# A change to a kernel

A Trainium2 kernel in raw Bass. Each change is traced through the code before it is run; then its result is given, and at the end why.

## The inputs

The reference program's inputs, by name, type and shape:

~~~text
L0_attn_z: float32 [4, 1024, 256]
L0_attn_ln_scale: float32 [256]
L0_attn_ln_bias: float32 [256]
L0_attn_w_qkv: float32 [256, 768]
L0_attn_w_proj: float32 [256, 256]
L0_attn_b_proj: float32 [256]
L0_ffn_index_b: int32 [512]
L0_ffn_index_t: int32 [512]
L0_ffn_sw1: float32 [128, 256]
L0_ffn_sb1: float32 [128]
L0_ffn_sw2: float32 [128, 256]
L0_ffn_sb2: float32 [128]
L0_ffn_sw3: float32 [256, 128]
L0_ffn_sb3: float32 [256]
L0_ffn_s_ln_g: float32 [128]
L0_ffn_s_ln_b: float32 [128]
L0_ffn_sg_w: float32 [1, 256]
L0_ffn_sg_b: float32 [1]
L0_ffn_eg_w: float32 [8, 256]
L0_ffn_eg_b: float32 [8]
L0_ffn_exp_bias: float32 [8]
L0_ffn_ew1: float32 [8, 128, 256]
L0_ffn_eb1: float32 [8, 128]
L0_ffn_ew2: float32 [8, 128, 256]
L0_ffn_eb2: float32 [8, 128]
L0_ffn_ew3: float32 [8, 256, 128]
L0_ffn_eb3: float32 [8, 256]
L0_ffn_sel_ln_g: float32 [128]
L0_ffn_sel_ln_b: float32 [128]
~~~

## The kernel

This version passes the check below. Parts that the changes do not touch are left out, as marked.

~~~python
from contextlib import ExitStack
import concourse.bass as bass
from concourse import mybir
P = 128
B, N, D = 4, 1024, 256
H, HD = 16, 16
E, F = 8, 128
M = 512
NT = N // P
KD = D // P
EPS = 1e-5
GH = 4
G = H // GH
HALF = 512
NH = N // HALF
HU = G * NH
QT = HALF // P
NPART = 6
KR = NPART * HD
KM = KR + 2
VS = HD + 1
VW = 32
MT = M // P
K_PARTS = [0, 1, 2, 0, 1, 0]
Q_PARTS = [0, 0, 0, 1, 1, 2]
SL = HU * NT
NS = B * SL
LEAD = 12
SLOTS = NS + LEAD + 3
def ring_order():
    at = {-1: [("z", 0, i) for i in range(4)] + [("qk", 0, c, h) for c in range(2) for h in range(NH)]
          + [("v", 0, i) for i in range(4)]}
    for t in range(SLOTS):
        w, tau = divmod(t, SL)
        e = t - LEAD
        fill = []
        if w < B and tau in (2, 3, 5, 6):
            fill.append(("qk", w, 2 + (tau - 2) // 3, (tau - 2) % 3))
        if w + 1 < B and 8 <= tau < 12:
            fill.append(("z", w + 1, tau - 8))
        if 1 <= w < B and 17 <= tau < 21:
            fill.append(("a", w - 1, tau - 17))
        if 1 <= w < B and 22 <= tau < 26:
            fill.append(("p", w - 1, tau - 22))
        if w + 1 < B and 27 <= tau < 31:
            fill.append(("v", w + 1, tau - 27))
        if 1 <= w < B and 36 <= tau < 40:
            fill.append(("x", w - 1, tau - 36))
        if 1 <= w < B and tau in (41, 42, 43, 46):
            fill.append(("h", w - 1, (41, 42, 43, 46).index(tau)))
        if w + 1 < B and tau in (44, 45, 47, 48):
            fill.append(("qk", w + 1, (tau - 44) // 3, (tau - 44) % 3))
        if 1 <= w < B and 55 <= tau < 57:
            fill.append(("u", w - 1, tau - 55))
        if 1 <= w < B and 58 <= tau < 62:
            fill.append(("w", w - 1, tau - 58))
        row = []
        if t < NS:
            row += [("max", t, 0), ("max", t, 1)]
        row += fill
        if t < NS:
            row += [("max", t, 2), ("max", t, 3)]
        if t % 8 == 1 and 0 <= t // 8 - 1 < B * HU:
            row.append(("mt", t // 8 - 1))
        if e >= 0 and e % 8 == 2 and 0 <= e // 8 - 1 < B * HU:
            row.append(("ot", e // 8 - 1))
        at[t] = row
    last = B - 1
    at[SLOTS] = ([("a", last, i) for i in range(4)] + [("p", last, i) for i in range(4)]
                 + [("x", last, i) for i in range(4)] + [("h", last, i) for i in range(4)]
                 + [("u", last, i) for i in range(2)] + [("w", last, i) for i in range(4)]
                 + [("gate",)] + [("mh", i) for i in range(2)] + [("oh",)] + [("me", i) for i in range(2)]
                 + [("mw", i) for i in range(2)] + [("mo", i) for i in range(2)])
    return at
RING_AT = ring_order()
RING = [item for t in range(-1, SLOTS + 1) for item in RING_AT[t]]
R_INDEX = {item: i for i, item in enumerate(RING)}
BY_ACT = ("z", "qk", "v", "a", "x", "u")
TAKEN = {}
for _item in RING:
    _who = _item[0] in BY_ACT
    TAKEN[_item] = (_who, sum(1 for k in TAKEN if TAKEN[k][0] == _who))
X_LOADS = [("pre", 0), ("pre", 1), ("pre", 2), ("post", 0), ("pre", 3), ("post", 1), ("post", 2), ("post", 3)]
def build(nc, x, ln_params, w_q, w_k, w_v, w_proj, b_proj, index_b, index_t, sw12, sb12, sw3, sb3,
          hidden_ln, gate_w, gate_b, exp_bias, ew12, ebias12, ew3, eb3, out):
    f32, bf16, i32, u32 = mybir.dt.float32, mybir.dt.bfloat16, mybir.dt.int32, mybir.dt.uint32
    ALU, ACT, AX = mybir.AluOpType, mybir.ActivationFunctionType, mybir.AxisListType
    x1_dram = nc.dram_tensor("x1_scratch", [B * N, D], f32, kind="Internal").ap()
    x_tiles = x.rearrange("b (t p) d -> b p t d", p=P)
    out_tiles = out.rearrange("b (t p) d -> b p t d", p=P)
    x1_tiles = x1_dram.rearrange("(b t p) d -> b p t d", p=P, t=NT)
    out_rows = out.rearrange("b n d -> (b n) d")
    with ExitStack() as ctx:
        def sb(name, shape, dt=f32):
            return ctx.enter_context(nc.sbuf_tensor(name, shape, dt))
        def sem(name):
            return ctx.enter_context(nc.semaphore(name))
        x_sb = sb("x_sb", [P, NT, D])
        zn = sb("zn", [P, NT, D])
# ... lines 100 to 106 left out
        resid = sb("resid", [P, N])
        parts = sb("parts", [P, 2, 3, N], bf16)
        qp = sb("qp", [P, NH, H, HALF], bf16)
        kp = sb("kp", [P, H, N], bf16)
        vaug = sb("vaug", [P, 2, NT, VS * H + VW - VS + 1])
        prob = sb("prob", [P, 2, GH, HALF])
        oT = sb("oT", [P, 2, HALF])
        wq = sb("wq", [P, KD, D])
        wk = sb("wk", [P, KD, D])
# ... lines 116 to 133 left out
        iotai = sb("iotai", [P, E], i32)
        mx = sb("mx", [P, 2, GH * QT * 2])
        nm = sb("nm", [P, 2, GH * QT])
        mp = sb("mp", [GH * QT, 2, 2, P], bf16)
        rsum = sb("rsum", [P, QT * GH])
        st6 = sb("st6", [P, NT, 6])
        LN = ["z", "y", "x", "u", "f"]
# ... lines 141 to 170 left out
        sbuf2 = [ctx.enter_context(nc.psum_tensor(f"sc{i}", [P, 2 * HALF], f32)) for i in range(2)]
        ring = [ctx.enter_context(nc.psum_tensor(f"ring{i}", [P, HALF], f32)) for i in range(3)]
        obank = ctx.enter_context(nc.psum_tensor("obank", [P, HALF], f32))
        s_first = sem("attention_weights_loaded")
        s_const = sem("constants_loaded")
        s_made = sem("constants_made")
        s_iota = sem("iota_made")
        s_vset = sem("value_operand_preset")
# ... lines 179 to 189 left out
        s_small = sem("value_operand_zeroed")
# ... lines 191 to 195 left out
        s_third = sem("third_part")
        s_pack = [sem("keys_stacked"), sem("queries_stacked")]
        s_nm = sem("negated_maxima")
        s_m1 = sem("maxima_first_part")
# ... lines 200 to 226 left out
            (bproj[:, :], b_proj.partition_broadcast(P)),
            (wp[:, :, :], w_proj.rearrange("(k p) n -> p k n", p=P)),
            (w12[:, :, :], sw12.rearrange("(k p) n -> p k n", p=P)),
            (w3[:, 0, :], sw3),
            (wg[:, :, :], gate_w.rearrange("(k p) n -> p k n", p=P)),
            (b12[:, :], sb12.partition_broadcast(P)),
            (b3[:, :], sb3.partition_broadcast(P)),
            (bgate[:, :], gate_b.partition_broadcast(P)),
            (bexp[:, :], exp_bias.partition_broadcast(P)),
            (eb12[:, :], ebias12),
            (ebo[:, :], eb3),
            (hln[:, :], hidden_ln),
        ]
        C_FIRST = 16 * len(first_loads)
        C_ALL = 16 * len(const_loads)
        PACK = [16 * NPART, 16 * NPART * NH]
        def x_count(kind, b):
            return 16 * (X_LOADS.index((kind, b)) + 1)
        @block.sync
        def _(sp):
            def load_x(b):
                sp.dma_start(x_sb[:, :, :], x_tiles[b, :, :, :]).then_inc(s_xin, 16)
            def pack(b, c, rs):
                if rs[0] == 0:
                    sp.wait_ge(s_third, 2 * KD * b + c + 1)
                    if b > 0:
                        sp.wait_ge(s_av, SL * (b - 1) + (SL // 2 if c < 2 else SL))
                mt = c // 2
                for r in rs:
                    rows = slice(r * HD, (r + 1) * HD)
                    if c % 2 == 0:
                        sp.dma_start(kp[rows, mt * 8:mt * 8 + 8, :], parts[:, 0, K_PARTS[r], :])\
                          .then_inc(s_pack[0], 16)
                    else:
                        for qh in range(NH):
                            sp.dma_start(qp[rows, qh, mt * 8:mt * 8 + 8, :],
                                         parts[:, 1, Q_PARTS[r], qh * HALF:(qh + 1) * HALF])\
                              .then_inc(s_pack[1], 16)
            load_x(0)
            for dst, src in first_loads:
                sp.dma_start(dst, src).then_inc(s_first, 16)
            sp.dma_start(idx_in[:, 0, :], index_b.rearrange("(p c) -> p c", p=P)).then_inc(s_idxin, 16)
            sp.dma_start(idx_in[:, 1, :], index_t.rearrange("(p c) -> p c", p=P)).then_inc(s_idxin, 16)
            for dst, src in const_loads:
                sp.dma_start(dst, src).then_inc(s_const, 16)
            pack(0, 0, range(NPART))
            pack(0, 1, range(NPART))
            sp.wait_ge(s_norm["z"], 1)
            load_x(1)
            for t in range(SLOTS):
                w, tau = divmod(t, SL)
                if t % 8 == 1 and 0 <= t // 8 - 1 < B * HU:
                    u = t // 8 - 1
                    g, qh = u % HU // NH, u % NH
                    sp.wait_ge(rv_free, TAKEN["mt", u][1] + 1)
                    for j in range(2):
                        sp.dma_start(qp[KR + j:KR + j + 1, qh, g * GH:(g + 1) * GH, :],
                                     mp[:, u % 2, j, :]).then_inc(s_mrow[u % 2], 16)
                if w < B and 12 <= tau < 18:
                    pack(w, 2 + (tau - 12) // 3, range((tau - 12) % 3 * 2, (tau - 12) % 3 * 2 + 2))
                if w + 1 < B and 50 <= tau < 56:
                    pack(w + 1, (tau - 50) // 3, range((tau - 50) % 3 * 2, (tau - 50) % 3 * 2 + 2))
                if 1 <= w < B and tau == 7:
                    if w + 1 < B:
                        sp.wait_ge(s_norm["z"], w + 2)
                    else:
                        sp.wait_ge(s_x1, w - 1)
                    load_x(w - 1)
                if 1 <= w < B and tau == 32:
                    sp.wait_ge(s_x1, w)
                    sp.dma_start(x1_tiles[w - 1, :, :, :], x1[:, :, :]).then_inc(s_x1st, 16)
                if tau == 33 and w + 2 < B:
                    if w == 0:
                        sp.wait_ge(s_norm["z"], 2)
                    load_x(w + 2)
                if 2 <= w < B and tau == 4:
                    sp.wait_ge(s_res, w - 1)
# ... lines 304 to 308 left out
            sp.dma_start(out_tiles[last - 1, :, :, :], hid[:, :, :]).then_inc(s_out, 16)
            sp.wait_ge(s_av, NS)
            sp.dma_start(we12, ew12.rearrange("(k p) e f -> p k e f", p=P)).then_inc(s_we, 16)
            sp.dma_start(we3, ew3).then_inc(s_we, 16)
# ... lines 313 to 318 left out
            sp.wait_ge(s_scat, 16 * MT)
        @block.gpsimd
        def _(pool):
            nc.gpsimd.memset(vaug[:, :, :, :], 0.0).then_inc(s_small, 1)
            nc.gpsimd.memset(ident[:, :], 0.0)
            nc.gpsimd.memset(pick[:, :, :], 0.0)
            nc.gpsimd.memset(mhalf[:, :], -0.5)
            nc.gpsimd.iota(iotai[:, :], pattern=[[1, E]], base=0, channel_multiplier=0).then_inc(s_iota, 1)
            pool.wait_ge(s_iota, 1)
            nc.gpsimd.affine_select(out=ident[:, :], in_=ident[:, :], compare_op=ALU.not_equal, fill=1.0,
                                    base=0, pattern=[[-1, P]], channel_multiplier=1)
            nc.gpsimd.affine_select(out=pick[:, :, :], in_=pick[:, :, :], compare_op=ALU.not_equal, fill=1.0,
                                    base=0, pattern=[[-1, E], [0, P]], channel_multiplier=1)\
                .then_inc(s_made, 1)
            pool.wait_ge(s_made, 1)
            nc.gpsimd.memset(kp[KR:KM, :, :], 1.0).then_inc(s_made, 1)
            pool.wait_ge(s_made, 2)
            pool.wait_ge(s_small, 1)
            nc.gpsimd.memset(vaug[:, :, :, 0:VS * H].rearrange("p a t (h c) -> p (a t) h c", c=VS)[:, :, :, HD:VS],
                             1.0).then_inc(s_vset, 1)
            steps = 0
            def step(ins):
                nonlocal steps
                ins.then_inc(s_pool, 1)
                steps += 1
                pool.wait_ge(s_pool, steps)
            def rstd_of(k, n, t0, T, a):
                pool.wait_ge(s_mean[k], n + 1)
                step(nc.gpsimd.tensor_scalar(lv[k][:, t0:t0 + T], mv[k][:, t0:t0 + T, 1], 1.0, EPS, ALU.mult, ALU.add))
                nc.gpsimd.tensor_tensor(rstd[k][:, a, t0:t0 + T], lv[k][:, t0:t0 + T], mhalf[:, 0:T], ALU.pow)\
                    .then_inc(s_rstd[k], 1)
            def neg_of(k, a):
                step(nc.gpsimd.tensor_scalar(neg[k][:, a, :], mv[k][:, :, 0], -1.0, 0.0, ALU.mult, ALU.add))
            def scaled(dst, src, k, a, scale, width):
                for t in range(NT):
                    ins = nc.gpsimd.tensor_scalar(dst[:, t, 0:width], src[:, t, 0:width], neg[k][:, a, t:t + 1],
                                                  scale[:, t:t + 1], ALU.add, ALU.mult)
                return ins
            def z_chain(b):
                a = b
                pool.wait_ge(s_xin, x_count("pre", b))
                rstd_of("z", b, 0, NT, a)
                neg_of("z", a)
                pool.wait_ge(s_rstd["z"], b + 1)
                step(nc.gpsimd.tensor_tensor(rr[:, :], rstd["z"][:, a, :], rstd["z"][:, a, :], ALU.mult))
                step(nc.gpsimd.tensor_tensor(vn[:, :], rr[:, :], mv["z"][:, :, 1], ALU.mult))
                step(nc.gpsimd.tensor_scalar(lv2[:, :], vn[:, :], 1.0, EPS, ALU.mult, ALU.add))
                step(nc.gpsimd.tensor_tensor(rstd2[:, :], lv2[:, :], mhalf[:, :], ALU.pow))
                step(nc.gpsimd.tensor_tensor(r12[:, :], rstd["z"][:, a, :], rstd2[:, :], ALU.mult))
                if b >= 3:
                    pool.wait_ge(r_full, R_INDEX["x", b - 3, 3] + 1)
                scaled(zn, x_sb, "z", a, r12, D).then_inc(s_norm["z"], 1)
            def z_with_bias(b):
                a = b
                pool.wait_ge(s_xin, x_count("post", b))
                if b > 0:
                    pool.wait_ge(s_res, b)
                    pool.wait_ge(s_x1st, 16 * b)
                scaled(x1, x_sb, "z", a, rstd["z"][:, a, :], D).then_inc(s_zs, 1)
                pool.wait_ge(s_zs, b + 1)
                nc.gpsimd.tensor_tensor(x1[:, :, :], x1[:, :, :],
                                        bproj[:, :].rearrange("p (o d) -> p o d", o=1).to_broadcast([P, NT, D]),
                                        ALU.add).then_inc(s_zb, 1)
            def split(b, c):
                n = 2 * KD * b + c
                pool.wait_ge(s_resid, n + 1)
                nc.gpsimd.tensor_scalar(parts[:, c % 2, 1, :], resid[:, :], 1.0, 0.0, ALU.mult, ALU.add)\
                    .then_inc(s_second, 1)
                pool.wait_ge(s_second, n + 1)
                nc.gpsimd.tensor_tensor(parts[:, c % 2, 2, :], resid[:, :], parts[:, c % 2, 1, :],
                                        ALU.subtract).then_inc(s_third, 1)
            z_chain(0)
            split(0, 0)
            split(0, 1)
            pool.wait_ge(s_const, C_ALL)
            for t in range(SLOTS):
                w, tau = divmod(t, SL)
# ... lines 396 to 401 left out
                if 1 <= w < B and tau == 26:
                    rstd_of("y", w - 1, 0, NT, 0)
                    neg_of("y", 0)
                    pool.wait_ge(s_rstd["y"], w)
                    scaled(x1, x1, "y", 0, rstd["y"][:, 0, :], D).then_inc(s_norm["y"], 1)
                    pool.wait_ge(s_norm["y"], w)
                    nc.gpsimd.tensor_tensor(x1[:, :, :], x1[:, :, :], x_sb[:, :, :], ALU.add).then_inc(s_x1, 1)
                if 1 <= w < B and tau == 32:
                    rstd_of("x", w - 1, 0, NT, 0)
                    neg_of("x", 0)
                    pool.wait_ge(s_rstd["x"], w)
                    if w + 1 < B:
                        pool.wait_ge(r_full, R_INDEX["z", w + 1, 3] + 1)
                    scaled(zn, x1, "x", 0, rstd["x"][:, 0, :], D).then_inc(s_norm["x"], 1)
                if w + 1 < B and tau in (46, 49):
                    split(w + 1, int(tau == 49))
                if 1 <= w < B and tau == 51:
                    rstd_of("u", w - 1, 0, NT, 0)
                    neg_of("u", 0)
                    pool.wait_ge(s_rstd["u"], w)
                    scaled(act, act, "u", 0, rstd["u"][:, 0, :], F).then_inc(s_norm["u"], 1)
                if 1 <= w < B and tau == 63:
                    rstd_of("f", w - 1, 0, NT, 0)
                    neg_of("f", 0)
                    pool.wait_ge(s_rstd["f"], w)
                    scaled(hid, hid, "f", 0, rstd["f"][:, 0, :], D).then_inc(s_norm["f"], 1)
                    pool.wait_ge(s_norm["f"], w)
                    nc.gpsimd.tensor_tensor(hid[:, :, :], hid[:, :, :], x1[:, :, :], ALU.add).then_inc(s_res, 1)
            z_with_bias(B - 1)
            for k in ("y", "x", "u", "f"):
                rstd_of(k, B - 1, 0, NT, 0)
            pool.wait_ge(s_x1st, 16 * B)
            pool.wait_ge(s_res, B)
            pool.wait_ge(s_idx, 7)
            for c in range(MT):
                nc.gpsimd.indirect_dma_start(x1[:, c, :], None, x1_dram,
# ... lines 438 to 442 left out
            rstd_of("f", B, 0, MT, 0)
            pool.wait_ge(s_out, 16 * B)
            pool.wait_ge(s_res, B + 1)
            for c in range(MT):
                nc.gpsimd.indirect_dma_start(out_rows,
                                             bass.IndirectOffsetOnAxis(ap=idx[:, c:c + 1].bitcast(u32), axis=0),
                                             hid[:, c, :], None).then_inc(s_scat, 16)
            pool.wait_ge(s_scat, 16 * MT)
        @block.scalar
        def _(sc):
            def take_r(*key):
                sc.wait_ge(r_full, R_INDEX[key] + 1)
                return ring[R_INDEX[key] % 3]
            def evac_T(dst, key, i, scale=1.0, bias=0.0):
                kk, h = i // NH, i % NH
                src = take_r(*key)
                nc.scalar.activation(dst[:, kk, h * HALF:(h + 1) * HALF], src[:, :], ACT.Identity, scale=scale,
                                     bias=bias).then_inc(ra_free, 1)
            def ring_item(key):
                kind, b = key[0], key[1]
                if kind == "z":
                    i = key[2]
                    if i == 0 and b > 0:
                        sc.wait_ge(r_full, R_INDEX["qk", b - 1, 3, 1] + 1)
                    evac_T(zT, key, i, lnp[:, 0, i // NH:i // NH + 1], lnp[:, 1, i // NH:i // NH + 1])
                elif kind == "qk":
                    c, h = key[2], key[3]
                    n = 2 * KD * b + c
                    half = slice(h * HALF, (h + 1) * HALF)
                    src = take_r(*key)
                    if h == 0 and n >= 1:
                        sc.wait_ge(s_resid, n)
                    if h == 0 and n >= 2:
                        sc.wait_ge(s_third, n - 1)
                        sc.wait_ge(s_pack[c % 2], PACK[c % 2] * (n // 2))
                    nc.scalar.activation(qkf[:, half], src[:, :], ACT.Copy).then_inc(s_part, 1)
                    nc.scalar.activation(parts[:, c % 2, 0, half], src[:, :], ACT.Copy).then_inc(ra_free, 1)
                elif kind == "v":
                    i = key[2]
                    src = take_r(*key)
                    if i == 0 and b >= 2:
                        sc.wait_ge(s_av, SL * (b - 1))
                    if i == 0 and b == 0:
                        sc.wait_ge(s_vset, 1)
                    nc.scalar.activation(
                        vaug[:, b % 2, 2 * i:2 * i + 2, 0:VS * H].rearrange("p t (h c) -> p t h c", c=VS)[:, :, :, 0:HD],
                        src[:, :].rearrange("p (t h d) -> p t h d", t=2, h=H), ACT.Copy).then_inc(ra_free, 1)
                elif kind == "a":
                    evac_T(yT, key, key[2])
                elif kind == "x":
                    if key[2] == 0:
                        sc.wait_ge(r_full, R_INDEX["p", b, 3] + 1)
                    evac_T(yT, key, key[2])
                elif kind == "u":
                    evac_T(yT, key, key[2], hln[:, 0:1], hln[:, 1:2])
            def tanh(n, t0, T):
                nc.scalar.activation(act[:, t0:t0 + T, :], hid[:, t0:t0 + T, 0:F], ACT.Tanh, scale=0.5)\
                    .then_inc(s_he, 1)
# ... lines 501 to 532 left out
            def take_s(i):
                sc.wait_ge(s_full, 2 * NS + i + 1)
                return sbuf2[i % 2]
            for kk in range(KD):
# ... lines 537 to 560 left out
        def _(pe):
            def open_r(*key):
                i = R_INDEX[key]
                if i >= 3:
                    by_act, n = TAKEN[RING[i - 3]]
                    pe.wait_ge(ra_free if by_act else rv_free, n + 1)
                return ring[i % 3]
            def open_s(i):
                if i >= 2:
                    pe.wait_ge(s_free, i - 1)
                return sbuf2[i % 2]
            def transpose_in(key, src, kk, h):
                dst = open_r(*key)
                for t in range(4):
                    ins = nc.tensor.transpose(dst[:, t * P:(t + 1) * P], src[:, 4 * h + t, kk * P:(kk + 1) * P],
                                              ident[:, :])
                ins.then_inc(r_full, 1)
            def project(key, src, i, w, kd):
                dst = open_r(*key)
                for t in range(2 * i, 2 * i + 2):
                    for k in range(kd):
                        ins = nc.tensor.matmul(dst[:, (t - 2 * i) * D:(t - 2 * i + 1) * D], src[:, k, t * P:(t + 1) * P],
                                               w[:, k, :], start=(k == 0), stop=(k == kd - 1))
                ins.then_inc(r_full, 1)
            def ring_item(key):
                kind, b = key[0], key[1]
                if kind == "z":
                    if key[2] == 0:
                        pe.wait_ge(s_norm["z"], b + 1)
                    transpose_in(key, zn, key[2] // NH, key[2] % NH)
                elif kind == "qk":
                    c, h = key[2], key[3]
                    if c == 0 and h == 0:
                        pe.wait_ge(ra_free, TAKEN["z", b, 3][1] + 1)
                    w, mt = (wk, wq)[c % 2], c // 2
                    dst = open_r(*key)
                    for k in range(KD):
                        ins = nc.tensor.matmul(dst[:, :], w[:, k, mt * P:(mt + 1) * P], zT[:, k, h * HALF:(h + 1) * HALF],
                                               start=(k == 0), stop=(k == KD - 1))
                    ins.then_inc(r_full, 1)
                elif kind == "v":
                    if key[2] == 0:
                        pe.wait_ge(ra_free, TAKEN["z", b, 3][1] + 1)
                    project(key, zT, key[2], wv, KD)
                elif kind == "a":
                    if key[2] == 0:
                        pe.wait_ge(rv_free, TAKEN["ot", HU * b + HU - 1][1] + 1)
                    transpose_in(key, anat, key[2] // NH, key[2] % NH)
                elif kind == "p":
                    if key[2] == 0:
                        pe.wait_ge(ra_free, TAKEN["a", b, 3][1] + 1)
                    project(key, yT, key[2], wp, KD)
                elif kind == "x":
                    if key[2] == 0:
                        pe.wait_ge(s_norm["x"], b + 1)
                    transpose_in(key, zn, key[2] // NH, key[2] % NH)
                elif kind == "h":
                    if key[2] == 0:
                        pe.wait_ge(ra_free, TAKEN["x", b, 3][1] + 1)
                    project(key, yT, key[2], w12, KD)
                elif kind == "u":
                    if key[2] == 0:
                        pe.wait_ge(s_norm["u"], b + 1)
                    transpose_in(key, act, 0, key[2])
                elif kind == "w":
                    if key[2] == 0:
                        pe.wait_ge(ra_free, TAKEN["u", b, 1][1] + 1)
                    project(key, yT, key[2], w3, 1)
            pe.wait_ge(s_made, 2)
            pe.wait_ge(s_first, C_FIRST)
            for key in RING_AT[-1]:
                ring_item(key)
            pe.wait_ge(s_const, C_ALL)
            for t in range(SLOTS):
                e = t - LEAD
                def max_products(js):
                    u = t // 8
                    g, qh = u % HU // NH, u % NH
                    if t % (SL // 2) == 0 and js[0] == 0:
                        k = t // (SL // 2)
                        for a in range(2):
                            pe.wait_ge(s_pack[a], PACK[a] * (k + 1))
                    for j in js:
                        n = (t % 8) * 4 + j
                        h, q0, kh = g * GH + n // (2 * QT), (n // 2) % QT * P, n % 2
                        dst = open_r("max", t, j)
                        nc.tensor.matmul(dst[:, :], qp[0:KR, qh, h, q0:q0 + P], kp[0:KR, h, kh * HALF:(kh + 1) * HALF],
                                         start=True, stop=True).then_inc(r_full, 1)
                def scores(a):
                    u, kt = e // 8, e % 8
                    g, qh = u % HU // NH, u % NH
                    dst = open_s(2 * e + a)
                    if kt == 0 and a == 0:
                        pe.wait_ge(s_mrow[u % 2], 32 * (u // 2 + 1))
                    for j in range(2):
                        h = g * GH + 2 * a + j
                        ins = nc.tensor.matmul(dst[:, j * HALF:(j + 1) * HALF], kp[0:KM, h, kt * P:(kt + 1) * P],
                                               qp[0:KM, qh, h, :], start=True, stop=True)
                    ins.then_inc(s_full, 1)
                def value_product(v):
                    u, kt = v // 8, v % 8
                    b, g = u // HU, u % HU // NH
                    if kt == 0 and u > 0:
                        pe.wait_ge(s_oT, u)
                    if v % SL == 0:
                        pe.wait_ge(ra_free, TAKEN["v", b, 3][1] + 1)
                    pe.wait_ge(s_free, 2 * v + 2)
                    for i in range(GH):
                        c0 = (g * GH + i) * VS
                        ins = nc.tensor.matmul(obank[i * VW:(i + 1) * VW, :], vaug[:, b % 2, kt, c0:c0 + VW],
                                               prob[:, v % 2, i, :], start=(kt == 0), stop=(kt == NT - 1))
                    ins.then_inc(s_av, 1)
                if 0 <= e < NS:
                    scores(0)
                if t < NS:
                    max_products(range(0, 2))
                if 0 <= e < NS:
                    scores(1)
                for key in RING_AT[t]:
                    if key[0] not in ("max", "mt", "ot"):
                        ring_item(key)
                if 0 <= e - 1 < NS:
                    value_product(e - 1)
                if t < NS:
                    max_products(range(2, 4))
                if t % 8 == 1 and 0 <= t // 8 - 1 < B * HU:
                    u = t // 8 - 1
                    dst = open_r("mt", u)
                    pe.wait_ge(s_nm, u + 1)
                    nc.tensor.transpose(dst[0:GH * QT, 0:P], nm[:, u % 2, :], ident[:, :]).then_inc(r_full, 1)
                if e >= 0 and e % 8 == 2 and 0 <= e // 8 - 1 < B * HU:
                    u = e // 8 - 1
                    dst = open_r("ot", u)
                    pe.wait_ge(s_oT, u + 1)
                    for c in range(QT):
                        ins = nc.tensor.transpose(dst[:, c * P:(c + 1) * P], oT[:, u % 2, c * P:(c + 1) * P], ident[:, :])
                    ins.then_inc(r_full, 1)
            last = B - 1
            for key in RING_AT[SLOTS]:
                if key[0] in ("a", "p", "x", "h", "u", "w"):
                    ring_item(key)
            S0 = 2 * NS
            pe.wait_ge(s_norm["x"], B + 1)
            for kk in range(KD):
                dst = open_s(S0 + kk)
                for t in range(MT):
                    ins = nc.tensor.transpose(dst[:, t * P:(t + 1) * P], zn[:, t, kk * P:(kk + 1) * P], ident[:, :])
                ins.then_inc(s_full, 1)
            pe.wait_ge(s_free, S0 + KD)
            dst = open_r("gate")
            for c in range(MT):
                for k in range(KD):
                    ins = nc.tensor.matmul(dst[:, c * 16:c * 16 + 1 + E], yT[:, k, c * P:(c + 1) * P], wg[:, k, :],
                                           start=(k == 0), stop=(k == KD - 1))
            ins.then_inc(r_full, 1)
# ... lines 716 to 719 left out
            for c in range(MT):
                ins = nc.tensor.transpose(dst[0:E, c * P:(c + 1) * P], onehot[:, c, :], ident[:, :])
            ins.then_inc(r_full, 1)
            pe.wait_ge(rv_free, TAKEN["oh",][1] + 1)
            for a in range(E // 2):
                dst = open_s(S0 + KD + a)
                for j in range(2):
                    ins = nc.tensor.matmul(dst[:, j * M:(j + 1) * M], pick[:, 2 * a + j, :], ohT,
                                           start=True, stop=True)
                ins.then_inc(s_full, 1)
            pe.wait_ge(s_norm["u"], B + 1)
            dst = open_s(S0 + KD + E // 2)
            for t in range(MT):
                ins = nc.tensor.transpose(dst[:, t * P:(t + 1) * P], act[:, t, :], ident[:, :])
            ins.then_inc(s_full, 1)
            pe.wait_ge(s_we, 32)
# ... lines 736 to 766 left out
        def _(ve):
            def take_r(*key):
                ve.wait_ge(r_full, R_INDEX[key] + 1)
                return ring[R_INDEX[key] % 3]
            def stats(k, src, n, t0, T, width):
                for t in range(t0, t0 + T):
                    ins = nc.vector.bn_stats(st6[:, t, :], src[:, t, 0:width])
                ins.then_inc(s_stats[k], 1)
                ve.wait_ge(s_stats[k], n + 1)
                for t in range(t0, t0 + T):
                    ins = nc.vector.bn_aggr(mv[k][:, t, :], st6[:, t, :])
                ins.then_inc(s_mean[k], 1)
            def normalize(k, n, dst, src, t0, T, width):
                ve.wait_ge(s_rstd[k], n + 1)
                for t in range(t0, t0 + T):
                    ins = nc.vector.tensor_scalar(dst[:, t, 0:width], src[:, t, 0:width], mv[k][:, t, 0:1],
                                                  rstd[k][:, 0, t:t + 1], ALU.subtract, ALU.mult)
                ins.then_inc(s_norm[k], 1)
            def add_bias(key, t, dst, bias):
                src = take_r(*key)
                return nc.vector.tensor_tensor(dst[:, t:t + 2, :], src[:, :].rearrange("p (t d) -> p t d", t=2),
                                               bias[:, :].rearrange("p (o d) -> p o d", o=1)
                                               .to_broadcast([P, 2, D]), ALU.add).then_inc(rv_free, 1)
            def add_x1(b, i):
                src = take_r("p", b, i)
                if i == 0:
                    ve.wait_ge(s_zb, b + 1)
                nc.vector.tensor_tensor(x1[:, 2 * i:2 * i + 2, :], src[:, :].rearrange("p (t d) -> p t d", t=2),
                                        x1[:, 2 * i:2 * i + 2, :], ALU.add).then_inc(rv_free, 1)
            def gated(n, t0, T):
                a = act[:, t0:t0 + T, :]
                ve.wait_ge(s_he, n + 1)
                nc.vector.scalar_tensor_tensor(a, a, 1.0, hid[:, t0:t0 + T, 0:F], ALU.add, ALU.mult)\
                    .then_inc(s_hc, 1)
                ve.wait_ge(s_hc, 2 * n + 1)
                nc.vector.scalar_tensor_tensor(a, a, 0.5, hid[:, t0:t0 + T, F:2 * F], ALU.mult, ALU.mult)\
                    .then_inc(s_hc, 1)
                ve.wait_ge(s_hc, 2 * n + 2)
            def finish(n, T):
                stats("f", hid, n, 0, T, D)
                normalize("f", n, hid, hid, 0, T, D)
                ve.wait_ge(s_norm["f"], n + 1)
                nc.vector.tensor_tensor(hid[:, 0:T, :], hid[:, 0:T, :], x1[:, 0:T, :], ALU.add)\
                    .then_inc(s_res, 1)
            def residual(b, c):
                n = 2 * KD * b + c
                ve.wait_ge(ra_free, TAKEN["qk", b, c, 1][1] + 1)
                if n >= 1:
                    ve.wait_ge(s_third, n)
                nc.vector.tensor_tensor(resid[:, :], qkf[:, :], parts[:, c % 2, 0, :], ALU.subtract)\
                    .then_inc(s_resid, 1)
            def ring_item(key):
                kind = key[0]
                if kind == "max":
                    t, j = key[1], key[2]
                    u, n = t // 8, (t % 8) * 4 + j
                    src = take_r(*key)
                    nc.vector.tensor_reduce(mx[:, u % 2, n:n + 1], src[:, :], AX.X, ALU.max).then_inc(rv_free, 1)
                    if n == 4 * 8 - 1:
                        ve.wait_ge(rv_free, TAKEN[key][1] + 1)
                        nc.vector.tensor_reduce(nm[:, u % 2, :], mx[:, u % 2, :].rearrange("p (n k) -> p n k", k=2),
                                                AX.X, ALU.max, negate=True).then_inc(s_nm, 1)
                elif kind == "mt":
                    u = key[1]
                    src = take_r(*key)
                    nc.vector.tensor_copy(mp[:, u % 2, 0, :], src[0:GH * QT, 0:P]).then_inc(s_m1, 1)
                    ve.wait_ge(s_m1, u + 1)
                    nc.vector.tensor_tensor(mp[:, u % 2, 1, :], src[0:GH * QT, 0:P], mp[:, u % 2, 0, :],
                                            ALU.subtract).then_inc(rv_free, 1)
                elif kind == "ot":
                    u = key[1]
                    b, g, qh = u // HU, u % HU // NH, u % NH
                    src = take_r(*key)
                    o = src[:, :].rearrange("p (c n) -> p c n", n=VW)
                    ve.wait_ge(rv_free, TAKEN[key][1])
                    if u % HU == 0 and b > 0:
                        ve.wait_ge(r_full, R_INDEX["a", b - 1, 3] + 1)
                    nc.vector.reciprocal(rsum[:, :], o[:, :, HD]).then_inc(s_rs, 1)
                    ve.wait_ge(s_rs, u + 1)
                    o4 = src[:, :].rearrange("p (q h n) -> p q h n", h=GH, n=VW)
                    r4 = rsum[:, :].rearrange("p (q h o) -> p q h o", h=GH, o=1).to_broadcast([P, QT, GH, HD])
                    a4 = anat[:, qh * QT:(qh + 1) * QT, g * GH * HD:(g + 1) * GH * HD]\
                        .rearrange("p q (h d) -> p q h d", h=GH)
                    nc.vector.tensor_tensor(a4, o4[:, :, :, 0:HD], r4, ALU.mult).then_inc(rv_free, 1)
                elif kind == "p":
                    add_x1(key[1], key[2])
                elif kind == "h":
                    add_bias(key, 2 * key[2], hid, b12)
                elif kind == "w":
                    add_bias(key, 2 * key[2], hid, b3)
# ... lines 857 to 965 left out
            nc.vector.tensor_tensor(wt2[:, :, :], ex2[:, :, :],
                                    sum2[:, :].rearrange("p (c o) -> p c o", o=1).to_broadcast([P, MT, 2]),
                                    ALU.mult).then_inc(s_mix, 1)
            ve.wait_ge(s_free, 2 * NS + KD + E // 2)
            for k in range(KD):
                for e in range(E):
# ... lines 972 to 984 left out
            normalize("u", B + 1, act, act, MT, MT, F)
            ve.wait_ge(s_free, 2 * NS + KD + E // 2 + 2)
            for e in range(E):
                ins = nc.vector.tensor_tensor(zm[:, e, :], yT[:, 1, 0:M], bc[:, e, :], ALU.mult)
# ... lines 989 to 994 left out
                ve.wait_ge(s_mix, 5 + 2 * c)
                nc.vector.scalar_tensor_tensor(hid[:, c, :], hid[:, c, :], wt2[:, c, 0:1], mout,
                                               ALU.mult, ALU.add).then_inc(s_mix, 1)
            ve.wait_ge(s_mix, 4 + 2 * MT)
            finish(B, MT)
def kernel(L0_attn_z, L0_attn_ln_scale, L0_attn_ln_bias, L0_attn_w_qkv, L0_attn_w_proj, L0_attn_b_proj,
           L0_ffn_index_b, L0_ffn_index_t, L0_ffn_sw1, L0_ffn_sb1, L0_ffn_sw2, L0_ffn_sb2, L0_ffn_sw3, L0_ffn_sb3,
           L0_ffn_s_ln_g, L0_ffn_s_ln_b, L0_ffn_sg_w, L0_ffn_sg_b, L0_ffn_eg_w, L0_ffn_eg_b, L0_ffn_exp_bias,
           L0_ffn_ew1, L0_ffn_eb1, L0_ffn_ew2, L0_ffn_eb2, L0_ffn_ew3, L0_ffn_eb3, L0_ffn_sel_ln_g,
           L0_ffn_sel_ln_b):
    import numpy as np
    import concourse.bacc as bacc
    from concourse.bass_utils import run_bass_kernel_spmd
    w_qkv = np.asarray(L0_attn_w_qkv).reshape(D, H, HD, 3)
    def tiles_of_8_heads(w):
        return w.reshape(D, 2, 8, HD).transpose(0, 1, 3, 2).reshape(D, D)
    sw1, sw2, ew1, ew2, ew3 = (np.asarray(a) for a in (L0_ffn_sw1, L0_ffn_sw2, L0_ffn_ew1, L0_ffn_ew2, L0_ffn_ew3))
    ln_params = np.stack([np.asarray(L0_attn_ln_scale), np.asarray(L0_attn_ln_bias)]).reshape(2, KD, P)
    arrays = {
        "x": L0_attn_z, "ln_params": ln_params.transpose(2, 0, 1),
        "w_q": tiles_of_8_heads(w_qkv[..., 0]), "w_k": tiles_of_8_heads(w_qkv[..., 1]),
        "w_v": w_qkv[..., 2].reshape(D, D), "w_proj": L0_attn_w_proj, "b_proj": L0_attn_b_proj,
        "index_b": L0_ffn_index_b, "index_t": L0_ffn_index_t,
        "sw12": np.concatenate([sw1.T, sw2.T], axis=1),
        "sb12": np.concatenate([np.asarray(L0_ffn_sb1), np.asarray(L0_ffn_sb2)]),
        "sw3": np.asarray(L0_ffn_sw3).T, "sb3": L0_ffn_sb3,
        "hidden_ln": np.stack([np.asarray(a) for a in (L0_ffn_s_ln_g, L0_ffn_s_ln_b, L0_ffn_sel_ln_g,
                                                       L0_ffn_sel_ln_b)], axis=1),
        "gate_w": np.concatenate([np.asarray(L0_ffn_sg_w).T, np.asarray(L0_ffn_eg_w).T], axis=1),
        "gate_b": np.concatenate([np.asarray(L0_ffn_sg_b), np.asarray(L0_ffn_eg_b)]),
        "exp_bias": L0_ffn_exp_bias,
# ... lines 1026 to 1031 left out
    args = [nc.dram_tensor(k, a.shape, mybir.dt.from_np(a.dtype), kind="ExternalInput").ap()
            for k, a in arrays.items()]
    args.append(nc.dram_tensor("out", (B, N, D), mybir.dt.float32, kind="ExternalOutput").ap())
    build(nc, *args)
    r = run_bass_kernel_spmd(nc, [arrays], core_ids=[0])
    return r.results[0]["out"]
~~~

## The check

Each version is built for the chip and then run in the instruction-level simulator with its race detector on. The run must end, and the outputs must be finite and agree with the reference within bounds. A version can fail by a data race, a semaphore race, a deadlock, NaN or inf, wrong values, a read of memory that it has not written, or a refusal by the build. The simulator fills memory that was never written with NaN and refuses most reads of bytes that still belong to an earlier tile.

## Change 1, to the kernel above

~~~diff
--- before.py
+++ after.py
@@ -1,3 +1,4 @@
+import struct
 from contextlib import ExitStack
 import concourse.bass as bass
 from concourse import mybir
@@ -15,14 +16,14 @@
 NH = N // HALF
 HU = G * NH
 QT = HALF // P
-NPART = 6
-KR = NPART * HD
-KM = KR + 2
+KR = 3 * HD
+KM = 64 + KR
 VS = HD + 1
 VW = 32
 MT = M // P
-K_PARTS = [0, 1, 2, 0, 1, 0]
-Q_PARTS = [0, 0, 0, 1, 1, 2]
+PRODUCTS = [(0, 0), (1, 0), (0, 1), (2, 0), (1, 1), (0, 2)]
+STACK = [(par, (64 * (par ^ (r // 3)) + r % 3 * HD), k, q) for r, (k, q) in enumerate(PRODUCTS) for par in range(2)]
+ONES = struct.unpack("<f", struct.pack("<HH", 0x3F80, 0x3F80))[0]
 SL = HU * NT
 NS = B * SL
 LEAD = 12
@@ -54,12 +55,9 @@
             fill.append(("u", w - 1, tau - 55))
         if 1 <= w < B and 58 <= tau < 62:
             fill.append(("w", w - 1, tau - 58))
-        row = []
+        row = fill
         if t < NS:
-            row += [("max", t, 0), ("max", t, 1)]
-        row += fill
-        if t < NS:
-            row += [("max", t, 2), ("max", t, 3)]
+            row += [("max", t, j) for j in range(4)]
         if t % 8 == 1 and 0 <= t // 8 - 1 < B * HU:
             row.append(("mt", t // 8 - 1))
         if e >= 0 and e % 8 == 2 and 0 <= e // 8 - 1 < B * HU:
@@ -81,6 +79,12 @@
     _who = _item[0] in BY_ACT
     TAKEN[_item] = (_who, sum(1 for k in TAKEN if TAKEN[k][0] == _who))
 X_LOADS = [("pre", 0), ("pre", 1), ("pre", 2), ("post", 0), ("pre", 3), ("post", 1), ("post", 2), ("post", 3)]
+def max_item(t, j):
+    p = (t % 8) * 2 + j // 2
+    return p // (2 * QT) * 2 + j % 2, p // 2 % QT, p % 2
+def max_column(t, j):
+    h, qt, kh = max_item(t, j)
+    return (h * QT + qt) * 2 + kh
 def build(nc, x, ln_params, w_q, w_k, w_v, w_proj, b_proj, index_b, index_t, sw12, sb12, sw3, sb3,
           hidden_ln, gate_w, gate_b, exp_bias, ew12, ebias12, ew3, eb3, out):
     f32, bf16, i32, u32 = mybir.dt.float32, mybir.dt.bfloat16, mybir.dt.int32, mybir.dt.uint32
@@ -239,29 +243,33 @@
         ]
         C_FIRST = 16 * len(first_loads)
         C_ALL = 16 * len(const_loads)
-        PACK = [16 * NPART, 16 * NPART * NH]
+        PACK = [16 * len(STACK), 16 * len(STACK) * NH]
         def x_count(kind, b):
             return 16 * (X_LOADS.index((kind, b)) + 1)
         @block.sync
         def _(sp):
             def load_x(b):
                 sp.dma_start(x_sb[:, :, :], x_tiles[b, :, :, :]).then_inc(s_xin, 16)
-            def pack(b, c, rs):
-                if rs[0] == 0:
+            def pack(b, c, lo, hi):
+                if lo == 0:
                     sp.wait_ge(s_third, 2 * KD * b + c + 1)
                     if b > 0:
                         sp.wait_ge(s_av, SL * (b - 1) + (SL // 2 if c < 2 else SL))
-                mt = c // 2
-                for r in rs:
-                    rows = slice(r * HD, (r + 1) * HD)
+                    if b == 0 and c < 2:
+                        sp.wait_ge(s_made, 2 + c)
+                for par, row, k, q in STACK[lo:hi]:
+                    rows, h0, src = slice(row, row + HD), c // 2 * 8 + par, slice(par * 64, par * 64 + 64)
                     if c % 2 == 0:
-                        sp.dma_start(kp[rows, mt * 8:mt * 8 + 8, :], parts[:, 0, K_PARTS[r], :])\
-                          .then_inc(s_pack[0], 16)
+                        sp.dma_start(kp[rows, h0:h0 + 7:2, :], parts[src, 0, k, :]).then_inc(s_pack[0], 16)
                     else:
                         for qh in range(NH):
-                            sp.dma_start(qp[rows, qh, mt * 8:mt * 8 + 8, :],
-                                         parts[:, 1, Q_PARTS[r], qh * HALF:(qh + 1) * HALF])\
-                              .then_inc(s_pack[1], 16)
+                            sp.dma_start(qp[rows, qh, h0:h0 + 7:2, :],
+                                         parts[src, 1, q, qh * HALF:(qh + 1) * HALF]).then_inc(s_pack[1], 16)
+            def pack_step(b, c, i):
+                if i < 3:
+                    pack(b, c, 4 * i, 4 * i + 4)
+                else:
+                    pack(b, c + 1, 2 * (i - 3), 2 * (i - 3) + 2)
             load_x(0)
             for dst, src in first_loads:
                 sp.dma_start(dst, src).then_inc(s_first, 16)
@@ -269,8 +277,8 @@
             sp.dma_start(idx_in[:, 1, :], index_t.rearrange("(p c) -> p c", p=P)).then_inc(s_idxin, 16)
             for dst, src in const_loads:
                 sp.dma_start(dst, src).then_inc(s_const, 16)
-            pack(0, 0, range(NPART))
-            pack(0, 1, range(NPART))
+            pack(0, 0, 0, len(STACK))
+            pack(0, 1, 0, len(STACK))
             sp.wait_ge(s_norm["z"], 1)
             load_x(1)
             for t in range(SLOTS):
@@ -282,10 +290,10 @@
                     for j in range(2):
                         sp.dma_start(qp[KR + j:KR + j + 1, qh, g * GH:(g + 1) * GH, :],
                                      mp[:, u % 2, j, :]).then_inc(s_mrow[u % 2], 16)
-                if w < B and 12 <= tau < 18:
-                    pack(w, 2 + (tau - 12) // 3, range((tau - 12) % 3 * 2, (tau - 12) % 3 * 2 + 2))
-                if w + 1 < B and 50 <= tau < 56:
-                    pack(w + 1, (tau - 50) // 3, range((tau - 50) % 3 * 2, (tau - 50) % 3 * 2 + 2))
+                if w < B and 12 <= tau < 21:
+                    pack_step(w, 2, tau - 12)
+                if w + 1 < B and 50 <= tau < 59:
+                    pack_step(w + 1, 0, tau - 50)
                 if 1 <= w < B and tau == 7:
                     if w + 1 < B:
                         sp.wait_ge(s_norm["z"], w + 2)
@@ -331,8 +339,9 @@
                                     base=0, pattern=[[-1, E], [0, P]], channel_multiplier=1)\
                 .then_inc(s_made, 1)
             pool.wait_ge(s_made, 1)
-            nc.gpsimd.memset(kp[KR:KM, :, :], 1.0).then_inc(s_made, 1)
-            pool.wait_ge(s_made, 2)
+            nc.gpsimd.memset(kp[32:64, :, :].rearrange("p h n -> p (h n)").bitcast(f32), ONES).then_inc(s_made, 1)
+            nc.gpsimd.memset(qp[32:64, :, :, :].rearrange("p a h n -> p (a h n)").bitcast(f32), 0.0).then_inc(s_made, 1)
+            pool.wait_ge(s_made, 3)
             pool.wait_ge(s_small, 1)
             nc.gpsimd.memset(vaug[:, :, :, 0:VS * H].rearrange("p a t (h c) -> p (a t) h c", c=VS)[:, :, :, HD:VS],
                              1.0).then_inc(s_vset, 1)
@@ -626,7 +635,7 @@
                     if key[2] == 0:
                         pe.wait_ge(ra_free, TAKEN["u", b, 1][1] + 1)
                     project(key, yT, key[2], w3, 1)
-            pe.wait_ge(s_made, 2)
+            pe.wait_ge(s_made, 1)
             pe.wait_ge(s_first, C_FIRST)
             for key in RING_AT[-1]:
                 ring_item(key)
@@ -641,10 +650,11 @@
                         for a in range(2):
                             pe.wait_ge(s_pack[a], PACK[a] * (k + 1))
                     for j in js:
-                        n = (t % 8) * 4 + j
-                        h, q0, kh = g * GH + n // (2 * QT), (n // 2) % QT * P, n % 2
+                        h, qt, kh = max_item(t, j)
+                        rows, h = slice(64 * (h % 2), 64 * (h % 2) + KR), g * GH + h
                         dst = open_r("max", t, j)
-                        nc.tensor.matmul(dst[:, :], qp[0:KR, qh, h, q0:q0 + P], kp[0:KR, h, kh * HALF:(kh + 1) * HALF],
+                        nc.tensor.matmul(dst[:, :], qp[rows, qh, h, qt * P:(qt + 1) * P],
+                                         kp[rows, h, kh * HALF:(kh + 1) * HALF],
                                          start=True, stop=True).then_inc(r_full, 1)
                 def scores(a):
                     u, kt = e // 8, e % 8
@@ -672,13 +682,12 @@
                     ins.then_inc(s_av, 1)
                 if 0 <= e < NS:
                     scores(0)
-                if t < NS:
-                    max_products(range(0, 2))
-                if 0 <= e < NS:
                     scores(1)
                 for key in RING_AT[t]:
                     if key[0] not in ("max", "mt", "ot"):
                         ring_item(key)
+                if t < NS:
+                    max_products(range(0, 2))
                 if 0 <= e - 1 < NS:
                     value_product(e - 1)
                 if t < NS:
@@ -819,10 +828,10 @@
                 kind = key[0]
                 if kind == "max":
                     t, j = key[1], key[2]
-                    u, n = t // 8, (t % 8) * 4 + j
+                    u, n = t // 8, max_column(t, j)
                     src = take_r(*key)
                     nc.vector.tensor_reduce(mx[:, u % 2, n:n + 1], src[:, :], AX.X, ALU.max).then_inc(rv_free, 1)
-                    if n == 4 * 8 - 1:
+                    if t % 8 == 7 and j == 3:
                         ve.wait_ge(rv_free, TAKEN[key][1] + 1)
                         nc.vector.tensor_reduce(nm[:, u % 2, :], mx[:, u % 2, :].rearrange("p (n k) -> p n k", k=2),
                                                 AX.X, ALU.max, negate=True).then_inc(s_nm, 1)
@@ -1007,7 +1016,7 @@
     from concourse.bass_utils import run_bass_kernel_spmd
     w_qkv = np.asarray(L0_attn_w_qkv).reshape(D, H, HD, 3)
     def tiles_of_8_heads(w):
-        return w.reshape(D, 2, 8, HD).transpose(0, 1, 3, 2).reshape(D, D)
+        return w.reshape(D, 2, 4, 2, HD).transpose(0, 1, 3, 4, 2).reshape(D, D)
     sw1, sw2, ew1, ew2, ew3 = (np.asarray(a) for a in (L0_ffn_sw1, L0_ffn_sw2, L0_ffn_ew1, L0_ffn_ew2, L0_ffn_ew3))
     ln_params = np.stack([np.asarray(L0_attn_ln_scale), np.asarray(L0_attn_ln_bias)]).reshape(2, KD, P)
     arrays = {
~~~

### Trace

1. Hunks in order.
 - `struct` import. KR=48, KM=112, `PRODUCTS`, `STACK` (12 entries), `ONES`.
 - `ring_order`: fill items first, then four maxima.
 - `max_item` and `max_column` are new.
 - `PACK` becomes [192, 384].
 - `pack` works by head parity, with stepped heads and half of `parts`, and waits on `s_made` for b=0, c<2.
 - `pack_step` runs over nine slots (12..20 and 50..58).
 - The Pool engine memsets `kp[32:64]` and `qp[32:64]` through an f32 view; `s_made` now reaches 3.
 - PE's first wait drops from 2 to 1.
 - Max products contract 48 rows from partition 0 or 64.
 - PE order: both scores, fill, max 0-1, value, max 2-3.
 - Vector uses `max_column` and a new trigger for `nm`.
 - Host weight columns are permuted by parity.

2. STACK rows. The row is `64 * (par ^ (r // 3)) + r % 3 * HD`. For par 0, r=0..2 gives rows 0,16,32 and r=3..5 gives 64,80,96. For par 1, r=0..2 gives 64,80,96 and r=3..5 gives 0,16,32. Every head thus fills rows 0..47 and 64..111. `PRODUCTS` holds (0,0),(1,0),(0,1),(2,0),(1,1),(0,2), the same six pairs as the old lists zipped. K and Q use the same row for the same r, so the sum over rows is the same.

3. Does the DMA put the right head in the right place? The host reshape (D,2,4,2,HD) with transpose (0,1,3,4,2) gives column par*64 + hd*4 + i, for head 2i+par. Source `parts[par*64 : +64]` has 64 rows in order hd*4+i. Destination `kp[rows, h0:h0+7:2, :]` has 16 rows by 4 heads, with h0 = mt*8+par. For h0=9 the heads are 9,11,13,15. Row hd, head i matches. The element count is 64*1024 on both sides. The old copy paired [16,8,N] with [128,N] in the same manner, and both sides keep partitions in dim 0. The slice step lies along the free dimension, which is legal.

4. Rows 32..63. Scores now read `kp[0:KM]` and `qp[0:KM]`, 112 rows. Who writes 48..63? `kp` is memset to the word 0x3F803F80, two bf16 ones. `ONES` is that exact fp32 (about 1.002), so no rounding alters it. `qp` rows are zero, then 48 and 49 take the two maximum parts through `qp[KR + j:...]`. Rows 50..63 give 1*0. Rows 48..49 give 1*(-max). No unwritten byte is contracted. The views hold 16*1024/2 = 8192 and 2*16*512/2 = 8192 words; start partition 32 with 32 rows is aligned, and GpSimd writes SBUF only.

5. Memset against pack. Both memsets touch rows 32..47, which the packs also write. SP waits `s_made` >= 2 + c: 2 before the first kp pack, 3 before the first qp pack. Can the second memset's increment satisfy the 2? Each Q7 core finishes its share of the first before starting the second, and completion needs all eight cores, so the first completes no later. Besides, `s_third` >= 1 comes from `split(0, 0)`, issued after `pool.wait_ge(s_made, 3)`. That orders everything.

6. PE wait lowered to 1. The first increment rides on the `pick` select, after the `ident` select in the same engine; a core finishes `ident` before `pick`, so completion covers both. The memset rows reach PE through SP's wait, then `s_pack` at t=0 (192 and 384). The mrow DMA to rows 48..49 is issued by SP after its wait for 3. The order that was removed is supplied elsewhere.

7. Pack counts. k: 12 DMAs*16=192. q: 24*16=384. `pack_step`: i=0,1,2 gives 0:4, 4:8, 8:12 for c; i=3..8 gives 0:2 .. 10:12 for c+1. Totals are 12 and 12. ACT's wait for n=2 is 192*1, for n=3 384*1. Last batch: n=14 needs 192*7, from n=0,2,..,12. PE waits PACK*(k+1) at t=32k; k=7 at t=224 needs the packs issued at tau 12..20 of w=3 (t=204..212), so they precede it.
 May a later pack fill an earlier wait? Pack (0,2) is issued at slot 12, after SP's mt wait at slot 9, hence after PE's t=0 wait. Middle: pack (2,0) needs `s_av` >= 96, produced at PE slot 108, after its wait at 96. Pack (2,2) needs 128, produced at slot 140, after the wait at 128.

8. Overwrites of old heads. (w,2) waits `s_av` >= 64w; scores up to e=64w-1 were issued at slot 64w+11, before value product 64w-1 at slot 64w+12. Matmuls complete in program order, so the readers have finished. For c<2 the wait of 64(b-1)+32 covers heads 0..7, the very set `mt*8+par` steps over.

9. Stretched packs and deadlock. mt DMAs at tau 17 and 57 now come between packs. The c+1 pack still begins at tau 15 and 53, as before, and carries the `s_third` wait; later steps have no wait. (w,0) needs the split issued at tau 46, (w,1) the one at 49. PE needs the tau-17 rows at slot 20. Splits for c=2,3 are in left-out lines, but their wait slots are unchanged.

10. Ring order. RING per slot is fill, max 0..3, mt, ot. PE emits fill, max 0-1, value, max 2-3, mt, ot: the same order. `TAKEN` and `R_INDEX` derive from it. Against the old order, scores(1), fill and value keep their mutual order; only max 0-1 moves, still before value. A copy out of obank placed before max 2 stays reachable. Fill "a" at tau 17 needs ot u=7, at t=78, tau 14. The ACT and Vector slot loops are left out.

11. Max indices. p = (t%8)*2 + j//2. t%8=0: p=0,0,1,1 gives heads 0,1, qt 0, kh 0 then 1, columns 0,8,1,9. t%8=4: p=8,9 gives heads 2,3, columns 16,24,17,25. t%8=7: p=14,15 gives qt 3, columns 22,30,23,31. All 32 columns are written once. The column is (h*4+qt)*2+kh, equal to the old n, so the pairwise fold into `nm` is unchanged. The trigger at t%8==7, j==3 is the last item, and the `rv_free` wait follows it.

12. Are 48-row products enough? Parity h%2 of the local head equals that of the global head, since g*4 is even, so rows 64*par..+48 hold products r=0..2. The maximum is slightly approximate, but softmax is invariant to the subtracted value, and the sum comes from the same prob. The error is harmless.

13. Row tiles. Consecutive max matmuls start at rows 0 and 64, both operands at the same partition, a legal start. The Trainium skill's PSUM page forbids different row tiles in one bank at once; j and j+1 take consecutive ring indices, hence different banks of three, and index i waits for i-3 to be released. Closed by `open_r`.

14. Weighing. No printed line yields a fault. The riskiest access is the scores' read of rows 48..63, closed by the two memsets and SP's `s_made` waits. Residual risk lies in the unseen slot loops and in the builder's handling of stepped DMA destinations or the wide bitcast. The forecast is a pass.

Verdict before the run: it passes the check (chance of passing: 80 in 100).

### Result

The version passed the check. It also gave the right result on a Trainium2 chip.

## Why change 1 passed

A near version failed with a data race:

~~~text
RaceCondition: Serialization hazard (Pool instruction with Q7 core 0 writing SBUF partitions 32-47 then Pool instruction with Q7 core 2 writing SBUF partitions 32-47): the earlier instruction is Pool instruction #14 and engine Pool is only synchronized with Pool instructions through #12 when the current instruction issues; two Q7 cores both reading, or both writing, the same 16 SBUF partitions at the same time can corrupt data and hang the Pool engine (seen on trn2 hardware). Make the Pool engine wait for the earlier instruction's completion before it issues the current one.
Earlier instruction:
[cut]
~~~

From that version to this one:

~~~diff
--- before.py
+++ after.py
@@ -342,4 +342,5 @@
             nc.gpsimd.memset(kp[32:64, :, :].rearrange("p h n -> p (h n)").bitcast(f32), ONES).then_inc(s_made, 1)
             nc.gpsimd.memset(qp[32:64, :, :, :].rearrange("p a h n -> p (a h n)").bitcast(f32), 0.0).then_inc(s_made, 1)
+            pool.wait_ge(s_made, 3)
             pool.wait_ge(s_small, 1)
             nc.gpsimd.memset(vaug[:, :, :, 0:VS * H].rearrange("p a t (h c) -> p (a t) h c", c=VS)[:, :, :, HD:VS],
~~~

The change could most easily have broken in the Pool preamble. `kp[32:64]` and `qp[32:64]` start at partition 32, so Q7 core 0 writes partitions 32-47. The next compute instruction, the memset of ones into `vaug`, starts at partition 0, so core 2 writes 32-47. Different bytes do not help: the hazard concerns two cores on the same 16 partitions.

Program order does not hold core 2 back until core 0 has finished. The Trainium skill's GPSIMD page says consecutive Pool instructions are no barrier between cores. The rule against two writers on the same 16 partitions comes from the message.

`pool.wait_ge(s_made, 3)` counts the `pick` select and both memsets, so both are complete before `vaug` is touched. `pool.wait_ge(s_small, 1)` covers only the early zero memset.

The near version differs by that one line. Its message has core 0, then core 2, writing 32-47, with Pool synchronized only through #12 against earlier instruction #14. The listing is cut, so the pair is likely the `qp` memset and the `vaug` memset of ones. The two row memsets share start 32 and hence the same core map.

In the earlier kernel, `pool.wait_ge(s_made, 2)` gave the same protection after `kp[KR:KM]`.

The trace in hindsight. The forecast was right, but no step tested the place most at risk. Step 5 quoted `pool.wait_ge(s_made, 3)` only to order the memsets before the packs, and step 14 named the read of rows 48..63 as riskiest. The shift of cores between start 32 and start 0 was never examined.

Step 9 is false in "mt DMAs at tau 17 and 57 now come between packs": the old range `12 <= tau < 18` already had the mt DMAs of tau 17 ahead of its last pack step; only tau 57 is new.

Step 10 rested on left-out lines for the copy out of `obank`, and step 9 for the splits of c=2 and 3. The pass settles, for the simulator, the stepped destinations and the wide bitcast; the chip run gave the right result too.

To carry over. When a Pool memset is moved to another start partition, recount which Q7 core serves each 16 partitions there and in the neighbouring Pool instructions. Where the cores differ, look for a Pool wait on the earlier instruction's completion, even if the bytes are disjoint.
